# A change to a kernel

A Trainium2 kernel in Tile for eight cores. Each change is traced through the code before it is run; then its result is given, and at the end why.

## The inputs

From the reference program:

~~~python
kernel_name = 'mk_macaron_d1_jaxref_r8_10ee32'
~~~

The reference program's inputs, by name, type and shape, before any split over the cores:

~~~text
L0_attn_x: bfloat16 [8, 512, 128]
L0_attn_Wq: bfloat16 [128, 1024]
L0_attn_Wk: bfloat16 [128, 1024]
L0_attn_Wv: bfloat16 [128, 1024]
L0_attn_Wo: bfloat16 [1024, 128]
L0_attn_bo: bfloat16 [128]
L0_ffn_switch_w: bfloat16 [128, 8]
L0_ffn_switch_b: bfloat16 [8]
L0_ffn_w1: bfloat16 [8, 128, 512]
L0_ffn_b1: bfloat16 [8, 512]
L0_ffn_w2: bfloat16 [8, 512, 128]
L0_ffn_b2: bfloat16 [8, 128]
~~~

## The kernel

This version passes the check below.

~~~python
import numpy as np
import ml_dtypes
import concourse.bass as bass
import concourse.tile as tile
from concourse import mybir
from concourse.libnrt import get_dma_mask_from_physical, logical_to_physical_core_id, CoreAddress
BF = mybir.dt.bfloat16
F32 = mybir.dt.float32
ALU = mybir.AluOpType
ACTF = mybir.ActivationFunctionType
AX = mybir.AxisListType
ENG = mybir.EngineType
def input_shard_spec():
    return {"L0_attn_x": (("core_a", "core_b", "hbm"), None, None)}
def _consts():
    bf = ml_dtypes.bfloat16
    f = 1.0 / 10000.0 ** (np.arange(0, 64, 2, dtype=np.float64) / 64)
    ang = np.arange(512)[None, :] * f[:, None]
    C = np.tile(np.cos(ang), (4, 1))
    S = np.tile(np.sin(ang), (4, 1))
    rope = np.stack([C, S], 1).astype(bf)
    return rope
def kernel(tc, ins, outs):
    nc = tc.nc
    out = outs[0]
    rope_np = _consts()
    rope_d = nc.inline_tensor(rope_np, name="c_rope")
    with (
        tc.sbuf_pool(name="const", bufs=1) as cp,
        tc.sbuf_pool(name="work", bufs=1) as wp,
        tc.sbuf_pool(name="dbl", bufs=2) as dp,
        tc.sbuf_pool(name="xep", bufs=6) as xp,
        tc.psum_pool(name="pbig", bufs=2) as pb,
        tc.psum_pool(name="pffn", bufs=2) as pf,
        tc.psum_pool(name="psml", bufs=2) as ps,
    ):
        xin = cp.tile([128, 4, 128], BF, name="xin")
        xv = ins["L0_attn_x"][0].rearrange("(i p) c -> p i c", p=128)
        nc.sync.dma_start(out=xin[:, 0:2], in_=xv[:, 0:2])
        nc.scalar.dma_start(out=xin[:, 2:4], in_=xv[:, 2:4])
        sw = cp.tile([128, 8], BF, name="sw")
        nc.sync.dma_start(out=sw[:], in_=ins["L0_ffn_switch_w"][:, :])
        small = cp.tile([128, 16], BF, name="small")
        nc.vector.memset(small[:], 0.0)
        nc.scalar.dma_start(out=small[0:1, 0:8], in_=ins["L0_ffn_switch_b"][:].rearrange("(o e) -> o e", o=1))
        idt = cp.tile([128, 128], BF, name="idt")
        nc.vector.memset(idt[:], 1.0)
        nc.gpsimd.affine_select(idt[:], idt[:], pattern=[[1, 128]], compare_op=ALU.is_equal, fill=0.0, base=0, channel_multiplier=-1)
        ident = idt[:]
        selt = cp.tile([128, 128], BF, name="selt")
        nc.vector.memset(selt[:], 0.0)
        nc.vector.memset(selt[0:1, :], 1.0)
        row0 = selt[:]
        w8t = cp.tile([128, 8], F32, name="w8t")
        nc.gpsimd.iota(w8t[:], pattern=[[-1, 8]], base=8, channel_multiplier=0, allow_small_or_imprecise_dtypes=True)
        w8 = w8t[:]
        w8pt = cp.tile([128, 1], F32, name="w8pt")
        nc.gpsimd.iota(w8pt[:], pattern=[[0, 1]], base=8, channel_multiplier=-1, allow_small_or_imprecise_dtypes=True)
        w8p = w8pt[:]
        warm = cp.tile([128, 1], F32, name="warm")
        nc.vector.memset(warm[:], 0.0)
        nc.scalar.activation(warm[:], warm[:], ACTF.Gelu_apprx_tanh)
        w1 = cp.tile([128, 8, 512], BF, name="w1")
        w1v = ins["L0_ffn_w1"].rearrange("e c f -> c e f")
        for q in range(4):
            nc.sync.dma_start(out=w1[:, 2 * q:2 * q + 2, :], in_=w1v[:, 2 * q:2 * q + 2, :])
        b1 = cp.tile([128, 512], BF, name="b1")
        b2 = cp.tile([128, 128], BF, name="b2")
        nc.vector.memset(b1[:], 0.0)
        nc.vector.memset(b2[:], 0.0)
        nc.scalar.dma_start(out=b1[0:8, :], in_=ins["L0_ffn_b1"][:, :])
        nc.scalar.dma_start(out=b2[0:8, :], in_=ins["L0_ffn_b2"][:, :])
        w2 = cp.tile([128, 8, 4, 128], BF, name="w2")
        w2v = ins["L0_ffn_w2"].rearrange("e (p k) d -> p e k d", k=4)
        for q in range(2):
            nc.sync.dma_start(out=w2[:, 4 * q:4 * q + 4], in_=w2v[:, 4 * q:4 * q + 4])
        wqk = cp.tile([128, 2, 1024], BF, name="wqk")
        nc.sync.dma_start(out=wqk[:, 0, :], in_=ins["L0_attn_Wq"][:, :])
        nc.sync.dma_start(out=wqk[:, 1, :], in_=ins["L0_attn_Wk"][:, :])
        rope = cp.tile([128, 2, 512], BF, name="rope")
        nc.sync.dma_start(out=rope[:], in_=rope_d[:, :, :])
        wv = cp.tile([128, 1024], BF, name="wv")
        nc.sync.dma_start(out=wv[:], in_=ins["L0_attn_Wv"][:, :])
        wo = cp.tile([128, 8, 128], BF, name="wo")
        nc.sync.dma_start(out=wo[:], in_=ins["L0_attn_Wo"].rearrange("(k p) d -> p k d", p=128))
        bo = cp.tile([128, 128], BF, name="bo")
        nc.sync.dma_start(out=bo[:], in_=ins["L0_attn_bo"][:].rearrange("(o d) -> o d", o=1).broadcast_to([128, 128]))
        b2h = cp.tile([128, 128], BF, name="b2h")
        nc.gpsimd.tensor_scalar(b2h[:], b2[:], 0.5, None, op0=ALU.mult)
        recv = cp.tile([128, 8, 4, 128], BF, name="recv")
        vx = [cp.tile([128, 16, 65], BF, name=f"vx{i}") for i in range(4)]
        for i in range(4):
            nc.gpsimd.memset(vx[i][:, :, 64:65], 1.0)
        nc.gpsimd.memset(recv[:], 0.0)
        I32 = mybir.dt.int32
        def run(g):
            for _ in g:
                pass
        def layernorm(x, key, tag="s"):
            st = wp.tile([128, 2, 6], F32, name=f"st{key}")
            mv = wp.tile([128, 2, 2], F32, name=f"mv{key}")
            rs = wp.tile([128, 2], F32, name=f"rs{key}")
            xn = wp.tile([128, 2, 128], BF, name=f"xn{key}")
            for i in range(2):
                nc.vector.bn_stats(st[:, i, :], x[i])
                nc.vector.bn_aggr(mv[:, i, :], st[:, i, :])
            vv = wp.tile([128, 2], F32, name=f"vv{key}")
            nv = wp.tile([128, 2], F32, name=f"nv{key}")
            tt = wp.tile([128, 2], F32, name=f"tt{key}")
            nc.vector.tensor_scalar(vv[:], mv[:, :, 1], 1e-5, None, op0=ALU.add)
            nc.vector.tensor_scalar(nv[:], mv[:, :, 1], 1e-5, -0.5, op0=ALU.add, op1=ALU.mult)
            nc.vector.tensor_scalar(tt[:].bitcast(I32), vv[:].bitcast(I32), 1, -1, op0=ALU.logical_shift_right, op1=ALU.bitwise_xor)
            nc.vector.tensor_scalar(rs[:].bitcast(I32), tt[:].bitcast(I32), 0x5f3759df + 1, None, op0=ALU.add)
            for _ in range(2):
                nc.vector.tensor_tensor(tt[:], rs[:], nv[:], op=ALU.mult)
                nc.vector.tensor_tensor(tt[:], tt[:], rs[:], op=ALU.mult)
                nc.vector.scalar_tensor_tensor(rs[:], tt[:], 1.5, rs[:], op0=ALU.add, op1=ALU.mult)
            for i in range(2):
                nc.vector.tensor_scalar(xn[:, i, :], x[i], mv[:, i, 0:1], rs[:, i:i + 1], op0=ALU.subtract, op1=ALU.mult)
            tp = ps.tile([128, 2, 128], BF, name=f"tp{key}", tag=tag)
            for i in range(2):
                nc.tensor.transpose(tp[:, i, :], xn[:, i, :], ident)
            xnT = wp.tile([128, 2, 128], BF, name=f"xnT{key}")
            nc.vector.tensor_copy(xnT[:], tp[:])
            return xnT
        def ffn(x, xo, key, solo, st=None):
            st = {} if st is None else st
            xnT = layernorm(x, key)
            xnTf = xnT[:].rearrange("p i t -> p (i t)")
            yield
            lg = ps.tile([128, 2, 8], F32, name=f"lg{key}", tag="s")
            for i in range(2):
                nc.tensor.matmul(lg[:, i, :], lhsT=xnT[:, i, :], rhs=sw[:], start=True, stop=False)
                nc.tensor.matmul(lg[:, i, :], lhsT=row0, rhs=small[:, 0:8], start=False, stop=True)
            mx = wp.tile([128, 2], F32, name=f"mx{key}")
            nc.vector.tensor_reduce(mx[:], lg[:], axis=AX.X, op=ALU.max)
            v = wp.tile([128, 2, 8], F32, name=f"v{key}")
            for i in range(2):
                nc.vector.scalar_tensor_tensor(v[:, i, :], lg[:, i, :], mx[:, i:i + 1], w8, op0=ALU.is_equal, op1=ALU.mult)
            vm = wp.tile([128, 2], BF, name=f"vm{key}")
            nc.vector.tensor_reduce(vm[:], v[:], axis=AX.X, op=ALU.max)
            eb = ps.tile([128, 2, 128], F32, name=f"eb{key}", tag="s")
            for i in range(2):
                nc.tensor.matmul(eb[:, i, :], lhsT=vm[:, i:i + 1].broadcast_to([128, 128]), rhs=ident, start=True, stop=True)
            ebs = wp.tile([128, 256], BF, name=f"ebs{key}")
            nc.vector.tensor_copy(ebs[:], eb[:].rearrange("p i t -> p (i t)"))
            mT = wp.tile([128, 256], BF, name=f"mT{key}")
            nmx = wp.tile([128, 2], F32, name=f"nmx{key}")
            nc.vector.tensor_scalar(nmx[:], mx[:], -0.5, None, op0=ALU.mult)
            th = wp.tile([128, 2, 8], F32, name=f"th{key}")
            for i in range(2):
                nc.scalar.activation(th[:, i, :], lg[:, i, :], ACTF.Tanh, bias=nmx[:, i:i + 1], scale=0.5)
            td = wp.tile([128, 2, 8], F32, name=f"td{key}")
            nc.vector.tensor_scalar(td[:], th[:], -1.0, 1.0, op0=ALU.mult, op1=ALU.add)
            nc.vector.reciprocal(td[:], td[:])
            nc.vector.scalar_tensor_tensor(td[:], th[:], 1.0, td[:], op0=ALU.add, op1=ALU.mult)
            sm = wp.tile([128, 2], F32, name=f"sm{key}")
            nc.vector.tensor_reduce(sm[:], td[:], axis=AX.X, op=ALU.add)
            yield
            if solo:
                hb = pb.tile([128, 4, 256], F32, name=f"h{key}", tag="b")
                hh = [hb[:, 2 * u:2 * u + 2] for u in range(2)]
            else:
                hh = [pf.tile([128, 2, 256], F32, name=f"h{key}{u}", tag="f")[:] for u in range(2)]
            for ep in range(4):
                for u in range(2):
                    e = 2 * ep + u
                    xe = xp.tile([128, 256], BF, name=f"xe{key}{e}", tag="xe")
                    nc.vector.scalar_tensor_tensor(xe[:], ebs[:], float(8 - e), xnTf, op0=ALU.is_equal, op1=ALU.mult)
                    for k in range(4):
                        nc.tensor.matmul(hh[k // 2][:, k % 2, :], lhsT=w1[:, e, k::4], rhs=xe[:], start=(e == 0 and k % 2 == 0), stop=False, skip_group_check=True)
                yield
            nc.vector.tensor_scalar(mT[:], ebs[:], w8p, None, op0=ALU.is_equal)
            mTf = mT[:]
            for k in range(4):
                nc.tensor.matmul(hh[k // 2][:, k % 2, :], lhsT=b1[:, k::4], rhs=mTf, start=False, stop=True, skip_group_check=True)
            if not st:
                st["hs"] = wp.tile([128, 4, 256], BF, name=f"hs{key}")
                st["gm"] = wp.tile([128, 2, 8], F32, name=f"gm{key}")
                st["acc"] = wp.tile([128, 2, 128], F32, name=f"acc{key}")
            hs, gm, acc = st["hs"], st["gm"], st["acc"]
            for u in range(2):
                nc.scalar.activation(hs[:, 2 * u:2 * u + 2, :], hh[u], ACTF.Gelu_apprx_tanh)
            gt = wp.tile([128, 2], F32, name=f"gt{key}")
            nc.vector.reciprocal(gt[:], sm[:])
            gh = wp.tile([128, 2], F32, name=f"gh{key}")
            nc.vector.tensor_scalar(gh[:], gt[:], 0.5, None, op0=ALU.mult)
            vmf = wp.tile([128, 2], F32, name=f"vmf{key}")
            nc.vector.tensor_copy(vmf[:], vm[:])
            for i in range(2):
                nc.vector.tensor_scalar(gm[:, i, :], v[:, i, :], vmf[:, i:i + 1], gh[:, i:i + 1], op0=ALU.is_equal, op1=ALU.mult)
            bsel = ps.tile([128, 2, 128], F32, name=f"bs{key}", tag="s")
            for i in range(2):
                nc.tensor.matmul(bsel[:, i, :], lhsT=mT[:, 128 * i:128 * i + 128], rhs=b2h[:], start=True, stop=True)
            for i in range(2):
                nc.vector.scalar_tensor_tensor(acc[:, i, :], bsel[:, i, :], gt[:, i:i + 1], x[i], op0=ALU.mult, op1=ALU.add)
            yield
            for i in range(2):
                for half in range(2):
                    if solo and (key == "f0" or i == 1):
                        y = pb.tile([128, 2, 4, 128], F32, name=f"y{key}{i}{half}", tag="b")[:, 0]
                    else:
                        y = pf.tile([128, 4, 128], F32, name=f"y{key}{i}{half}", tag="f")[:]
                    for k in range(4):
                        nc.tensor.matmul(y, lhsT=hs[:, k, 128 * i:128 * i + 128],
                                         rhs=w2[:, 4 * half:4 * half + 4, k, :], start=(k == 0), stop=(k == 3))
                    for e in range(4 * half, 4 * half + 4):
                        dst = xo[i] if e == 7 else acc[:, i, :]
                        nc.vector.scalar_tensor_tensor(dst, y[:, e % 4, :], gm[:, i, e:e + 1], acc[:, i, :], op0=ALU.mult, op1=ALU.add)
                    yield
        rks = {}
        xbs = [cp.tile([128, 2, 128], F32, name=f"xb{h}") for h in range(2)]
        rct = cp.tile([128, 4, 16], F32, name="rct")
        def attn(x, xo, hf):
            aT = layernorm(x, f"a{hf}", "s")
            aTf = aT[:].rearrange("p i t -> p (i t)")
            xb = xbs[hf]
            for i in range(2):
                nc.gpsimd.tensor_tensor(xb[:, i, :], x[i], bo[:], op=ALU.add)
            at = [wp.tile([128, 1024], BF, name=f"at{hf}{i}") for i in range(2)]
            def proj(g):
                pq = pb.tile([128, 2, 2, 256], F32, name=f"pq{hf}{g}", tag="b")
                for z in range(2):
                    for par in range(2):
                        nc.tensor.matmul(pq[:, z, par, :], lhsT=wqk[:, z, 256 * g + par:256 * g + 256:2], rhs=aTf, start=True, stop=True)
                qs = dp.tile([128, 4, 256], BF, name=f"qs{hf}{g}", tag="qs")
                nc.scalar.copy(qs[:], pq[:].rearrange("p z a t -> p (z a) t"))
                t1 = dp.tile([128, 2, 2, 256], BF, name=f"t1{hf}{g}", tag="t1")
                t2 = dp.tile([128, 2, 2, 256], BF, name=f"t2{hf}{g}", tag="t2")
                Cb = rope[:, 0:1, 256 * hf:256 * hf + 256].broadcast_to([128, 4, 256])
                Sb = rope[:, 1:2, 256 * hf:256 * hf + 256].broadcast_to([128, 4, 256])
                nc.vector.tensor_tensor(t1[:].rearrange("p z a t -> p (z a) t"), qs[:], Cb, op=ALU.mult)
                nc.vector.tensor_tensor(t2[:].rearrange("p z a t -> p (z a) t"), qs[:], Sb, op=ALU.mult)
                r = wp.tile([128, 2, 2, 256], BF, name=f"r{hf}{g}")
                nc.vector.tensor_tensor(r[:, :, 0, :], t1[:, :, 0, :], t2[:, :, 1, :], op=ALU.subtract)
                (nc.gpsimd if g >= 2 else nc.vector).tensor_tensor(r[:, :, 1, :], t2[:, :, 0, :], t1[:, :, 1, :], op=ALU.add)
                rks[hf, g] = r
            def vproj(i):
                pv = pb.tile([128, 16, 64], F32, name=f"pv{hf}{i}", tag="b")
                for half in range(2):
                    nc.tensor.matmul(pv[:, 8 * half:8 * half + 8, :], lhsT=aT[:, i, :], rhs=wv[:, 512 * half:512 * half + 512], start=True, stop=True)
                nc.scalar.copy(vx[2 * hf + i][:, :, 0:64], pv[:])
            def scores(g):
                rq = rks[hf, g]
                loc = {}
                if hf == 0:
                    banks = [[(0, 0, 256), (1, 256, 128)]]
                else:
                    banks = [[(0, 0, 256), (1, 256, 256)], [(2, 0, 256), (3, 256, 128)]]
                for bi, bank in enumerate(banks):
                    w = sum(b[2] for b in bank)
                    scs = [pb.tile([128, 2, 512], F32, name=f"sc{hf}{g}{pr}{bi}", tag="b") for pr in range(2)]
                    for (j, off, n) in bank:
                        rk = rks[j // 2, g]
                        for par in range(2):
                            for hh in range(4):
                                hp = 32 * hh
                                nc.tensor.matmul(scs[hh // 2][:, hh % 2, off:off + n], lhsT=rk[hp:hp + 32, 1, par, 128 * (j % 2):128 * (j % 2) + 128],
                                                 rhs=rq[hp:hp + 32, 0, par, 256 - n:256], start=(par == 0), stop=(par == 1),
                                                 tile_position=(hp, 0))
                    for pr in range(2):
                        pt = dp.tile([128, 2, w], BF, name=f"pt{hf}{g}{pr}{bi}", tag=f"pt{pr}{bi}")
                        nc.scalar.activation(pt[:], scs[pr][:, :, 0:w], ACTF.Exp, scale=0.125)
                        for (j, off, n) in bank:
                            if j // 2 == hf:
                                nc.gpsimd.affine_select(pt[:, :, off:off + 128], pt[:, :, off:off + 128], pattern=[[0, 2], [1, 128]], compare_op=ALU.is_ge, fill=0.0, base=0, channel_multiplier=-1)
                            loc[pr, j] = (pt, off + n)
                return loc
            def pvout(g, loc):
                for i in range(2):
                    it = 2 * hf + i
                    o = ps.tile([128, 4, 65], F32, name=f"o{hf}{g}{i}", tag="s")
                    for hh in range(4):
                        for j in range(it + 1):
                            pt, e = loc[hh // 2, j]
                            c0 = e - 256 + 128 * i
                            nc.tensor.matmul(o[:, hh, :], lhsT=pt[:, hh % 2, c0:c0 + 128], rhs=vx[j][:, 4 * g + hh, :],
                                             start=(j == 0), stop=(j == it))
                    rc = rct[:, it, 4 * g:4 * g + 4]
                    nc.vector.reciprocal(rc, o[:, :, 64])
                    nc.vector.tensor_tensor(at[i][:, 256 * g:256 * g + 256].rearrange("p (h d) -> p h d", h=4), o[:, :, 0:64],
                                            rc.rearrange("p (h o) -> p h o", o=1).broadcast_to([128, 4, 64]), op=ALU.mult)
            yield
            proj(0)
            proj(1)
            yield
            prev = None
            for g in range(4):
                loc = scores(g)
                yield
                if g == 0:
                    vproj(0)
                    vproj(1)
                    yield
                if g + 2 < 4:
                    proj(g + 2)
                    yield
                if prev is not None:
                    pvout(g - 1, prev)
                    yield
                prev = loc
            pvout(3, prev)
            yield
            fin = [wout(at[i][:], xb[:, i, :], xo[i], f"{hf}{i}") for i in range(2)]
            for f in fin:
                next(f)
            yield
            for f in fin:
                run(f)
            if hf == 1:
                guard()
            yield
        def wout(a, xbi, dst, key):
            aTs = dp.tile([128, 8, 128], BF, name=f"aTs{key}", tag="aTs")
            tp = ps.tile([128, 8, 128], BF, name=f"otp{key}", tag="s")
            for k in range(8):
                nc.tensor.transpose(tp[:, k, :], a[:, 128 * k:128 * k + 128], ident)
            nc.scalar.copy(aTs[:], tp[:])
            yield
            op = ps.tile([128, 128], F32, name=f"op{key}", tag="s")
            for k in range(8):
                nc.tensor.matmul(op[:], lhsT=aTs[:, k, :], rhs=wo[:, k, :], start=(k == 0), stop=(k == 7))
            nc.vector.tensor_tensor(dst, op[:], xbi, op=ALU.add)
        flag = cp.tile([1, 1], I32, name="flag")
        def guard():
            rv = rct[:].rearrange("p a b -> p (a b)")
            cl = wp.tile([128, 64], F32, name="g_cl")
            nc.vector.tensor_scalar(cl[:], rv, 1e-25, 1e25, op0=ALU.max, op1=ALU.min)
            nc.vector.tensor_tensor(cl[:], cl[:], rv, op=ALU.is_equal)
            rd = wp.tile([128, 1], F32, name="g_rd")
            nc.vector.tensor_reduce(rd[:], cl[:], axis=AX.X, op=ALU.add)
            rb = wp.tile([128, 1], BF, name="g_rb")
            nc.vector.tensor_copy(rb[:], rd[:])
            fp = ps.tile([1, 1], F32, name="g_fp", tag="s")
            nc.tensor.matmul(fp[:], lhsT=rb[:], rhs=vx[0][:, 0, 64:65], start=True, stop=True)
            nc.vector.tensor_copy(flag[:], fp[:])
        def slow_attn():
            ral = wp.tile([128, 2, 4, 2, 512], BF, name="ral")
            val = wp.tile([128, 4, 16, 65], BF, name="val")
            atl = wp.tile([128, 4, 1024], BF, name="atl")
            mng = wp.tile([128, 4, 512], BF, name="mng")
            for i in range(4):
                nc.gpsimd.tensor_copy(val[:, i], vx[i][:])
            for h in range(2):
                for g in range(4):
                    nc.vector.tensor_copy(ral[:, :, g, :, 256 * h:256 * h + 256], rks[h, g][:])
            nc.gpsimd.memset(mng[:], 0.0)
            nc.gpsimd.affine_select(mng[:], mng[:], pattern=[[128, 4], [-1, 512]], compare_op=ALU.is_ge, fill=-1e30, base=0, channel_multiplier=1)
            with tc.For_i(0, 4, 1) as g:
                kst = wp.tile([128, 2, 512], BF, name="kst")
                nc.vector.tensor_copy(kst[:], ral[:, 1, bass.ds(g, 1)].rearrange("p o a t -> p (o a) t"))
                vst = wp.tile([128, 4, 4, 65], BF, name="vst")
                nc.vector.tensor_copy(vst[:], val[:, :, bass.ds(g * 4, 4), :])
                with tc.For_i(0, 4, 1) as i:
                    qst = wp.tile([128, 2, 128], BF, name="qst")
                    nc.vector.tensor_copy(qst[:], ral[:, 0, bass.ds(g, 1), :, bass.ds(i * 128, 128)].rearrange("p o a t -> p (o a) t"))
                    atst = wp.tile([128, 4, 64], BF, name="atst")
                    for hd in range(4):
                        hp = 32 * hd
                        sc = ps.tile([128, 512], F32, name=f"sl_sc{hd}", tag="s")
                        for par in range(2):
                            nc.tensor.matmul(sc[:], lhsT=qst[hp:hp + 32, par, :], rhs=kst[hp:hp + 32, par, :], start=(par == 0), stop=(par == 1), tile_position=(hp, 0))
                        ms = wp.tile([128, 512], F32, name=f"sl_ms{hd}", tag="sl_ms")
                        nc.vector.tensor_tensor(ms[:], sc[:], mng[:, bass.ds(i, 1), :].rearrange("p o t -> p (o t)"), op=ALU.add)
                        nm = wp.tile([128, 1], F32, name=f"sl_nm{hd}", tag="sl_nm")
                        nc.vector.tensor_reduce(nm[:], ms[:], axis=AX.X, op=ALU.max)
                        nc.vector.tensor_scalar(nm[:], nm[:], -0.125, None, op0=ALU.mult)
                        pp = wp.tile([128, 512], BF, name=f"sl_pp{hd}", tag="sl_pp")
                        dn = wp.tile([128, 1], F32, name=f"sl_dn{hd}", tag="sl_dn")
                        nc.scalar.activation(pp[:], ms[:], ACTF.Exp, bias=nm[:], scale=0.125, accum_out=dn[:])
                        nc.vector.reciprocal(dn[:], dn[:])
                        tp = ps.tile([128, 4, 128], BF, name=f"sl_tp{hd}", tag="s")
                        for j in range(4):
                            nc.tensor.transpose(tp[:, j, :], pp[:, 128 * j:128 * j + 128], ident)
                        pT = wp.tile([128, 4, 128], BF, name=f"sl_pT{hd}", tag="sl_pT")
                        nc.vector.tensor_copy(pT[:], tp[:])
                        o = ps.tile([128, 64], F32, name=f"sl_o{hd}", tag="s")
                        for j in range(4):
                            nc.tensor.matmul(o[:], lhsT=pT[:, j, :], rhs=vst[:, j, hd, 0:64], start=(j == 0), stop=(j == 3))
                        nc.vector.tensor_scalar(atst[:, hd, :], o[:], dn[:], None, op0=ALU.mult)
                    nc.vector.tensor_copy(atl[:, bass.ds(i, 1), bass.ds(g * 256, 256)].rearrange("p o d -> p (o d)"), atst[:].rearrange("p h d -> p (h d)"))
            x2l = wp.tile([128, 4, 128], F32, name="x2l")
            xbl = wp.tile([128, 4, 128], F32, name="xbl")
            for h in range(2):
                nc.gpsimd.tensor_copy(xbl[:, 2 * h:2 * h + 2], xbs[h][:])
            with tc.For_i(0, 4, 1) as i:
                sat = wp.tile([128, 1024], BF, name="sl_at")
                nc.vector.tensor_copy(sat[:], atl[:, bass.ds(i, 1)].rearrange("p o d -> p (o d)"))
                sxb = wp.tile([128, 128], F32, name="sl_xb")
                nc.vector.tensor_copy(sxb[:], xbl[:, bass.ds(i, 1)].rearrange("p o d -> p (o d)"))
                sx = wp.tile([128, 128], F32, name="sl_x2")
                run(wout(sat[:], sxb[:], sx[:], "sl"))
                nc.vector.tensor_copy(x2l[:, bass.ds(i, 1)].rearrange("p o d -> p (o d)"), sx[:])
            return x2l
        def slow():
            x2l = slow_attn()
            yl = wp.tile([128, 4, 128], BF, name="sl_yl")
            st = {}
            with tc.For_i(0, 2, 1) as h:
                sx = wp.tile([128, 2, 128], F32, name="sl_sx")
                nc.vector.tensor_copy(sx[:], x2l[:, bass.ds(h * 2, 2)])
                sy = wp.tile([128, 2, 128], BF, name="sl_sy")
                g = ffn([sx[:, i, :] for i in range(2)], [sy[:, i, :] for i in range(2)], "sl", True, st)
                steps(g, 7)
                keep = {k: wp.tile(list(t.shape), t.dtype, name="sl_k" + k) for k, t in st.items()}
                for k, t in st.items():
                    nc.vector.tensor_copy(keep[k][:], t[:])
                run(g)
                nc.vector.tensor_copy(yl[:, bass.ds(h * 2, 2)], sy[:])
            for k, t in keep.items():
                nc.vector.tensor_copy(g1s[k][:], t[:])
            nc.vector.tensor_copy(parts[0][:], yl[:, 0:2])
        x0 = [xin[:, i, :] for i in range(4)]
        x1 = [cp.tile([128, 128], F32, name=f"x1{i}")[:] for i in range(4)]
        x2 = [cp.tile([128, 128], F32, name=f"x2{i}")[:] for i in range(4)]
        parts = [cp.tile([128, n, 128], BF, name=f"mine{h}") for h, n in enumerate((2, 1, 1))]
        mine = [parts[0][:, 0, :], parts[0][:, 1, :], parts[1][:, 0, :], parts[2][:, 0, :]]
        hot = cp.tile([128, 256], BF, name="hot")
        nc.vector.memset(hot[:], 0.0)
        def heat(n):
            sink = pf.tile([128, 256], F32, name=f"sink{n}", tag="f")
            for _ in range(n):
                nc.tensor.matmul(sink[:], lhsT=hot[:, 0:128], rhs=hot[:], start=True, stop=True)
        def weave(gens, order):
            for c in order:
                next(gens[c], None)
        def steps(g, n):
            for _ in range(n):
                next(g)
        def merge(ga, na, gb, nb):
            gens, n, done, live = [ga, gb], [na, nb], [0, 0], [True, True]
            while any(live):
                c = [d / m if l else 1e9 for d, m, l in zip(done, n, live)]
                w = 0 if c[0] <= c[1] else 1
                try:
                    next(gens[w])
                    done[w] += 1
                except StopIteration:
                    live[w] = False
        with tc.collective(replica_groups=[list(range(8))], shared_outs=[recv[:]], sems=3) as cc:
            g1s = {}
            g1 = ffn(x2[2:4], mine[2:4], "g1", True, g1s)
            weave({
                "E": ffn(x0[0:2], x1[0:2], "f0", True),
                "F": ffn(x0[2:4], x1[2:4], "f1", False),
                "A": attn(x1[0:2], x2[0:2], 0),
                "B": attn(x1[2:4], x2[2:4], 1),
                "H": g1,
                "G": ffn(x2[0:2], mine[0:2], "g0", False),
            }, "EEFFEEEEEEEEEAFFFFFAAFAFAFAFAAAABAAABBABABBGBGBGBGBGBGBGBBBHHHGHGHGHGH")
            def send(n):
                lo, hi = ((0, 2), (2, 3), (3, 4))[n]
                for arm in tc.SwitchCoreId([ENG.Pool], n=128):
                    lg = arm.logical
                    rank = lg % 8
                    base = lg - rank
                    dst_phys = logical_to_physical_core_id(base, 0)
                    dst = CoreAddress.from_physical(dst_phys)
                    mask = get_dma_mask_from_physical(int(arm) % 128, dst_phys)
                    if rank != 0:
                        cc.remote_dma(recv[:, rank, lo:hi], parts[n][:], remote_sem=cc.sems[n], pid=dst.pnc, routing_id=dst.rid, dma_engine_mask=mask)
                    else:
                        cc.wait_entry_barrier(synchronizes=[recv[:]])
                        tot = 0
                        for r in range(1, 8):
                            sp = logical_to_physical_core_id(base + r, 0)
                            tot += bin(get_dma_mask_from_physical(sp, dst_phys)).count("1")
                        cc.wait_inc(cc.sems[n], tot, acquire=[recv[:, :, lo:hi]])
                nc.sync.dma_start(out=out[0].rearrange("(i p) c -> p i c", p=128)[:, lo:hi], in_=parts[n][:])
                for i in range(lo, hi):
                    nc.sync.dma_start(out=out[1:8, 128 * i:128 * i + 128, :].rearrange("r p c -> p r c"), in_=recv[:, 1:8, i, :])
            good = nc.values_load(flag[0:1, 0:1], min_val=0, max_val=8192, skip_runtime_bounds_check_because="a count of 8192 flags")
            with tc.If(good < 8192, preferred_fallthrough_block=True):
                slow()
            send(0)
            steps(g1, 2)
            send(1)
            run(g1)
            send(2)
~~~

## The check

Each version is built for the chip and then run in the instruction-level simulator with its race detector on. The run must end, and the outputs must be finite and agree with the reference within bounds. A version can fail by a data race, a semaphore race, a deadlock, NaN or inf, wrong values, a read of memory that it has not written, or a refusal by the build. The simulator fills memory that was never written with NaN and refuses most reads of bytes that still belong to an earlier tile. Tile gives a tile its slot at its first write; tiles of one tag take their slots in the order in which the code first writes them, while other ready work may be reordered; a deadlock over slots is found when the kernel is built.

## Change 1, to the kernel above

~~~diff
--- before.py
+++ after.py
@@ -104,17 +104,7 @@
             for i in range(2):
                 nc.vector.bn_stats(st[:, i, :], x[i])
                 nc.vector.bn_aggr(mv[:, i, :], st[:, i, :])
-            vv = wp.tile([128, 2], F32, name=f"vv{key}")
-            nv = wp.tile([128, 2], F32, name=f"nv{key}")
-            tt = wp.tile([128, 2], F32, name=f"tt{key}")
-            nc.vector.tensor_scalar(vv[:], mv[:, :, 1], 1e-5, None, op0=ALU.add)
-            nc.vector.tensor_scalar(nv[:], mv[:, :, 1], 1e-5, -0.5, op0=ALU.add, op1=ALU.mult)
-            nc.vector.tensor_scalar(tt[:].bitcast(I32), vv[:].bitcast(I32), 1, -1, op0=ALU.logical_shift_right, op1=ALU.bitwise_xor)
-            nc.vector.tensor_scalar(rs[:].bitcast(I32), tt[:].bitcast(I32), 0x5f3759df + 1, None, op0=ALU.add)
-            for _ in range(2):
-                nc.vector.tensor_tensor(tt[:], rs[:], nv[:], op=ALU.mult)
-                nc.vector.tensor_tensor(tt[:], tt[:], rs[:], op=ALU.mult)
-                nc.vector.scalar_tensor_tensor(rs[:], tt[:], 1.5, rs[:], op0=ALU.add, op1=ALU.mult)
+            nc.gpsimd.tensor_scalar(rs[:], mv[:, :, 1], 1e-5, -0.5, op0=ALU.add, op1=ALU.pow)
             for i in range(2):
                 nc.vector.tensor_scalar(xn[:, i, :], x[i], mv[:, i, 0:1], rs[:, i:i + 1], op0=ALU.subtract, op1=ALU.mult)
             tp = ps.tile([128, 2, 128], BF, name=f"tp{key}", tag=tag)
~~~

### Trace

1. The diff has one hunk, in `layernorm`. It removes the tiles `vv{key}`, `nv{key}`, `tt{key}` (each [128, 2] F32 in `wp`) and ten VectorE instructions: two `tensor_scalar` on the variance, two integer ones, and two passes of three Newton operations. It adds one GpSimd `tensor_scalar` that reads `mv[:, :, 1]`, adds 1e-5, raises to -0.5 and writes `rs[:]`. No PSUM tag, semaphore or DMA line changes.

2. Operand placement. `mv = wp.tile([128, 2, 2], F32, ...)` and `rs = wp.tile([128, 2], F32, ...)` come from `tc.sbuf_pool(name="work", bufs=1)`. Both are SBUF, so the rule in the Trainium skill's PSUM page that GpSimd cannot touch PSUM is not met. Input `mv[:, :, 1]` has shape [128, 2] with a step of two elements, 8 bytes; output is [128, 2] with step one. Counts agree at two per partition. Start byte of the input is 4 past the tile start, a multiple of the 4-byte element.

3. Who writes the bytes? For i=0, `nc.vector.bn_aggr(mv[:, i, :], st[:, i, :])` writes `mv[:, 0, 0:2]`; for i=1, `mv[:, 1, 0:2]`. Element 1 of each is the variance, the same slice the removed `vv` and `nv` lines read. Both writes precede the GpSimd read in program order, and the dependency is RAW across VectorE to Pool on a tile, which Tile covers with a semaphore. The next reader, `rs[:, i:i + 1]` in the VectorE subtract-multiply, is RAW Pool to VectorE, covered likewise.

4. Is any removed name used elsewhere? `vv`, `nv` and `tt` occur only inside the removed lines. `I32` is defined before `layernorm` and is still used by `flag`. `rs` was first written by the removed bitcast add; now the Pool instruction writes all 128 x 2 elements. No unwritten byte is read.

5. Arithmetic. The removed code computed the seed 0x5f3759df minus half the bits of v+1e-5, then two Newton steps r*(1.5 - 0.5*v*r*r), an approximation of (v+1e-5)^-0.5. The new line computes (v+1e-5)^-0.5 directly through `op0=ALU.add, op1=ALU.pow`. Order is op0 with 1e-5, then op1 with exponent -0.5, the base being the running value, as with the removed `op0=ALU.add, op1=ALU.mult` form. Variance is not negative, so the base is at least about 1e-5 and the largest result about 316: finite. Could a slightly negative variance arise? `bn_aggr` is unchanged, and the old code needed a positive argument as well. The values agree to within the approximation of two Newton steps, far below the BF16 rounding of `xn`.

6. Is `pow` legal on GpSimd with an F32 operand? The printed kernel already issues `nc.gpsimd.tensor_scalar(b2h[:], b2[:], 0.5, None, op0=ALU.mult)`, which shows the instruction form on Pool but not `pow` or a second operation. The Trainium skill does not say which ALU operations GpSimd's `tensor_scalar` takes; its GPSIMD page describes software kernels on the Q7 cores. This stays an open risk of a build refusal, with no printed line to support one.

7. Pool neighbours. In `attn`, the next Pool work is `nc.gpsimd.tensor_tensor(xb[:, i, :], x[i], bo[:], op=ALU.add)`; it depends on `x[i]` and `bo`, not on `rs`. The skill's GPSIMD page warns that a Pool instruction reading partitions another core wrote in the preceding one needs a wait. Here the input was written by VectorE and the output is read by VectorE, and each core handles its own 16 partitions, so that hazard does not arise.

8. Could the Pool queue deadlock? The Pool waits only on `bn_aggr`; `bn_aggr` waits on `x[i]`. In the "A" and "B" weave those come from `ffn` accumulation on VectorE. Pool's `affine_select` on `pt` is traced in generator order, so every awaited producer is earlier in trace order. Pool also runs `SwitchCoreId` arms, but only after the whole weave. The last `layernorm` is reached in `slow()`, inside `tc.If`, before `send(0)`. No cycle forms.

9. Loop reuse. In `slow()`, `For_i(0, 2, 1)` runs `ffn` with key "sl": `rssl` and `mvsl` are written and read again each trip. WAR between VectorE reading `rs` and Pool rewriting it is crossed by the back-edge barrier. The branch adds one Pool instruction per trip; `keep` copies only `st`, untouched. Space shrinks by three 8-byte tiles per key.

10. Weighing: no ordering, space or initialisation fault was found. The riskiest new access is the Pool read of `mv[:, :, 1]`, closed by the `bn_aggr` writes traced before it. The one residual doubt is acceptance of `pow` on Pool. The forecast is that this version passes.

Verdict before the run: it passes the check (chance of passing: 80 in 100).

### Result

The version was refused by the build.

~~~text
AssertionError: tensor_scalar on nc.gpsimd: op0=add and op1=pow must each be one of bypass, add, subtract, mult, max, min, is_equal, is_gt, is_ge, is_le, is_lt, the Pool engine's TENSOR_SCALAR op set (neuron-cc: NCC_IXCG966 "Instruction engine check failed (Pool)"; a bit-vector op pair is a Vector-engine-only form there, NCC_IBIR766). not_equal and the bit-vector ops run on nc.vector.tensor_scalar; divide, pow, mod and abs_max on neither engine's tensor_scalar
~~~

## Trying a fix

The build refuses `op1=pow` in the added `nc.gpsimd.tensor_scalar(rs[:], ...)`: step 6 left this open and step 10 weighed it as acceptable. The message lists Pool's operations, which include add and mult, and says that pow runs on neither engine's `tensor_scalar`, so changing the engine cannot cure it. It also keeps bit-vector operations on VectorE. A repair has to form (v + 1e-5)^-0.5 from listed operations. The removed seed and two Newton steps do so: their shift and xor must stay on VectorE, while the sum, the scaled negative and the Newton arithmetic can run on Pool, which keeps the change's move off VectorE. A `Sqrt` on ScalarE would abandon the change's move to Pool. No other printed line uses pow.

~~~diff
--- before.py
+++ after.py
@@ -105,5 +105,16 @@
                 nc.vector.bn_stats(st[:, i, :], x[i])
                 nc.vector.bn_aggr(mv[:, i, :], st[:, i, :])
-            nc.gpsimd.tensor_scalar(rs[:], mv[:, :, 1], 1e-5, -0.5, op0=ALU.add, op1=ALU.pow)
+            vv = wp.tile([128, 2], F32, name=f"vv{key}")
+            nv = wp.tile([128, 2], F32, name=f"nv{key}")
+            tt = wp.tile([128, 2], F32, name=f"tt{key}")
+            nc.gpsimd.tensor_scalar(vv[:], mv[:, :, 1], 1e-5, None, op0=ALU.add)
+            nc.gpsimd.tensor_scalar(nv[:], mv[:, :, 1], 1e-5, -0.5, op0=ALU.add, op1=ALU.mult)
+            nc.vector.tensor_scalar(tt[:].bitcast(I32), vv[:].bitcast(I32), 1, -1, op0=ALU.logical_shift_right, op1=ALU.bitwise_xor)
+            nc.vector.tensor_scalar(rs[:].bitcast(I32), tt[:].bitcast(I32), 0x5f3759df + 1, None, op0=ALU.add)
+            for _ in range(2):
+                nc.gpsimd.tensor_tensor(tt[:], rs[:], nv[:], op=ALU.mult)
+                nc.gpsimd.tensor_tensor(tt[:], tt[:], rs[:], op=ALU.mult)
+                nc.gpsimd.tensor_scalar(tt[:], tt[:], 1.5, None, op0=ALU.add)
+                nc.gpsimd.tensor_tensor(rs[:], tt[:], rs[:], op=ALU.mult)
             for i in range(2):
                 nc.vector.tensor_scalar(xn[:, i, :], x[i], mv[:, i, 0:1], rs[:, i:i + 1], op0=ALU.subtract, op1=ALU.mult)
~~~

Every Pool `tensor_scalar` now uses only add and mult, and the integer pair runs on VectorE exactly as in the passing kernel. The three small tiles return, so the space total equals the passing version's. Each Newton step splits its add and multiply but computes the same values. New are the crossings between VectorE and Pool, ordered by Tile, and F32 `mult` in Pool's `tensor_tensor`, a form not printed before. Both look safe, so passing is likely. Chance of passing: 91 in 100.

The patched version passed the check.

The run confirms that the build accepts the Pool operations and that the outputs stay within bounds; the patched version was not run on a chip. The patch cures the fault but gives up the single direct power, and two integer instructions stay on VectorE. "A repair has to form (v + 1e-5)^-0.5 from listed operations" is too strong: the list binds Pool's `tensor_scalar` only, and the patch's shift and xor are outside it.

## Why change 1 failed

The deciding rule comes from the message: each operation of a `tensor_scalar` on Pool is checked on its own against Pool's set, so one accepted operation does not carry the other. Shapes, memory and ordering play no part. Before the change, the bit operations stood on VectorE and the Newton passes used add and mult, so `layernorm` formed the power without asking any engine for one.

On a chip. The build refuses this version, so no program exists and nothing reaches a chip.

The trace in hindsight. Step 6 asked the right question, "Is `pow` legal on GpSimd with an F32 operand?", and then left it as "an open risk", and step 10 forecast a pass. The printed code gave a warning: the passing kernel uses no `pow` anywhere and spends ten VectorE instructions per `layernorm` on a bit trick and two Newton passes. That does not name the permitted set, but it makes an unused operation on an engine the main risk of the change, deserving more than a residual doubt. The removed count in step 1 is right, and the patched version returns to the same arithmetic with the work of eight of those ten instructions moved to Pool, where each Newton pass takes four instructions instead of three.

Step 5 is false where it says that the new line computes the power "directly": by the message, pow runs on neither engine's `tensor_scalar`.

To carry over. When a change moves arithmetic to another engine, or uses an ALU operation the passing code never uses, check that operation against the set accepted for that engine and that instruction, each of op0 and op1 separately. The message leaves pow out for `tensor_scalar` on Pool and on VectorE alike.
